# A change to a kernel

A Trainium2 kernel in Tile for eight cores. Each change is traced through the code before it is run; then its result is given, and at the end why.

## The inputs

From the reference program:

~~~python
kernel_name = 'mk_adaln_d1_jaxref_r8_92bda3'
~~~

The reference program's inputs, by name, type and shape, before any split over the cores:

~~~text
L0_attn_x: bfloat16 [4, 1024, 128]
L0_attn_Wq: bfloat16 [128, 128]
L0_attn_Wk: bfloat16 [128, 128]
L0_attn_Wv: bfloat16 [128, 128]
L0_attn_Wo: bfloat16 [128, 128]
L0_ffn_rw1: bfloat16 [128, 128]
L0_ffn_rb1: bfloat16 [128]
L0_ffn_rw2: bfloat16 [128, 8]
L0_ffn_rb2: bfloat16 [8]
L0_ffn_we1: bfloat16 [8, 128, 512]
L0_ffn_be1: bfloat16 [8, 512]
L0_ffn_we2: bfloat16 [8, 512, 128]
L0_ffn_be2: bfloat16 [8, 128]
L0_c: bfloat16 [4, 128]
L0_wmod: bfloat16 [128, 768]
~~~

## The kernel

This version passes the check below. Lines that stand in the diff are not repeated here, as marked.

~~~python
# ... lines 1 to 4 stand in the diff
F32 = mybir.dt.float32
F32R = mybir.dt.float32r
BF = mybir.dt.bfloat16
AF = mybir.ActivationFunctionType
# ... lines 9 to 14 stand in the diff
NH = 16
# ... lines 16 to 21 stand in the diff
def _rope_table():
    pos = np.arange(1024, dtype=np.float32)
# ... lines 24 to 65 stand in the diff
        nc.sync.dma_start(out=rw1b[:], in_=ins["L0_ffn_rw1"][:, :])
        rw2b = cst.tile([128, 8], BF, name="rw2b")
        nc.sync.dma_start(out=rw2b[:], in_=ins["L0_ffn_rw2"][:, :])
        rb2b = cst.tile([1, 8], BF, name="rb2b")
        nc.sync.dma_start(out=rb2b[:], in_=ins["L0_ffn_rb2"][:].rearrange("(o d) -> o d", o=1))
        be2b = cst.tile([1, NE, 128], BF, name="be2b")
# ... lines 72 to 345 stand in the diff
~~~

## The check

Each version is built for the chip and then run in the instruction-level simulator with its race detector on. The run must end, and the outputs must be finite and agree with the reference within bounds. A version can fail by a data race, a semaphore race, a deadlock, NaN or inf, wrong values, a read of memory that it has not written, or a refusal by the build. The simulator fills memory that was never written with NaN and refuses most reads of bytes that still belong to an earlier tile. Tile gives a tile its slot at its first write; tiles of one tag take their slots in the order in which the code first writes them, while other ready work may be reordered; a deadlock over slots is found when the kernel is built.

## Change 1, to the kernel above

~~~diff
--- before.py
+++ after.py
@@ -1,4 +1,6 @@
 import math
+from collections import deque
+from contextlib import ExitStack
 import numpy as np
 import concourse.bass as bass
 from concourse import mybir
@@ -9,6 +11,7 @@
 OP = mybir.AluOpType
 AX = mybir.AxisListType
 PSUM = bass.MemoryType.PSUM
+ET = mybir.EngineType
 D = 128
 NT = 8
 NQ = 4
@@ -16,6 +19,8 @@
 HD = 8
 NE = 8
 EPS = 1e-5
+ORDER = (0, 2, 1, 3)
+LEAD = 5
 def input_shard_spec():
     b = ("core_a", "core_b")
     return {"L0_attn_x": (b, None, None), "L0_c": (b, None)}
@@ -24,42 +29,55 @@
     fr = np.exp(np.arange(0, HD, 2, dtype=np.float32) * np.float32(-math.log(10000.0) / HD)).astype(np.float32)
     ang = (pos[:, None] * fr[None, :]).astype(np.float32)
     return np.concatenate([np.cos(ang), -np.sin(ang)], axis=1).astype(np.float32)
+def _const_table():
+    t = np.zeros((128, 132), np.float32)
+    t[:, 0:128] = np.eye(128)
+    r = np.arange(128) // 32
+    t[:, 128] = (r % 2 == 0)
+    t[:, 129] = (r % 2 == 1)
+    t[:, 130] = EPS
+    t[:, 131] = -0.5
+    return t
 def kernel(tc, ins, outs):
     nc = tc.nc
     out = outs[0]
     x, c = ins["L0_attn_x"], ins["L0_c"]
     table = nc.inline_tensor(_rope_table(), name="rope_table")
-    ident_d = nc.inline_tensor(np.eye(128, dtype=np.float32), name="ident_table")
+    const_d = nc.inline_tensor(_const_table(), name="const_table")
     pid = nc.sync.partition_id()
     half = pid % 2
     own0 = half * 512
     oth0 = (1 - half) * 512
-    from contextlib import ExitStack
     with ExitStack() as es:
         cst = es.enter_context(tc.sbuf_pool(name="cst", bufs=1))
         wrk = es.enter_context(tc.sbuf_pool(name="wrk", bufs=2))
-        pex = es.enter_context(tc.tile_pool(name="pex", bufs=2, space=PSUM))
-        pmx = es.enter_context(tc.tile_pool(name="pmx", bufs=1, space=PSUM))
+        pex = es.enter_context(tc.tile_pool(name="pex", bufs=3, space=PSUM))
+        pmx = es.enter_context(tc.tile_pool(name="pmx", bufs=2, space=PSUM))
         pms = es.enter_context(tc.tile_pool(name="pms", bufs=1, space=PSUM))
-        def ex2():
-            return pex.tile([128, 2, 512], F32, tag="ex", name="ex")
+        es.enter_context(tc.manual_schedule(engines={ET.PE, ET.DVE, ET.Activation, ET.Pool}))
+        def ex1(shape=(128, 512), dt=F32):
+            return pex.tile(list(shape), dt, tag="ex", name="ex")
+        def mx2():
+            return pmx.tile([128, 2, 512], F32, tag="mx", name="mx")
+        def ms1(shape, dt=F32):
+            return pms.tile(list(shape), dt, tag="ms", name="ms")
         xt = cst.tile([128, NT, 128], BF, name="xt")
         nc.sync.dma_start(out=xt[:, 0:4, :], in_=x[0, bass.ds(own0, 512), :].rearrange("(t p) d -> p t d", p=128))
         nc.sync.dma_start(out=xt[:, 4:8, :], in_=x[0, bass.ds(oth0, 512), :].rearrange("(t p) d -> p t d", p=128))
-        idf = cst.tile([128, 128], F32, name="idf")
-        nc.scalar.dma_start(out=idf[:], in_=ident_d[:, :])
+        pack = cst.tile([34, 128], BF, name="pack")
+        nc.scalar.dma_start(out=pack[33:34, :], in_=c[:, :])
+        nc.scalar.dma_start(out=pack[0:32, :], in_=ins["L0_ffn_be1"][:, :].rearrange("e (b h) -> (e b) h", h=128))
+        nc.scalar.dma_start(out=pack[32:33, :], in_=ins["L0_ffn_rb1"][:].rearrange("(o d) -> o d", o=1))
+        cf = cst.tile([128, 132], F32, name="cf")
+        nc.gpsimd.dma_start(out=cf[:], in_=const_d[:, :])
+        wmod = cst.tile([128, 768], BF, name="wmod")
+        nc.gpsimd.dma_start(out=wmod[:], in_=ins["L0_wmod"][:, :])
         wqkv = cst.tile([128, 3, 128], BF, name="wqkv")
         for i, n in enumerate(("L0_attn_Wq", "L0_attn_Wk", "L0_attn_Wv")):
             nc.scalar.dma_start(out=wqkv[:, i, :], in_=ins[n][:, :])
-        pack = cst.tile([34, 128], BF, name="pack")
-        nc.gpsimd.dma_start(out=pack[33:34, :], in_=c[:, :])
-        wmod = cst.tile([128, 768], BF, name="wmod")
-        nc.gpsimd.dma_start(out=wmod[:], in_=ins["L0_wmod"][:, :])
         tab = cst.tile([128, NT, 8], F32, name="tab")
         nc.sync.dma_start(out=tab[:, 0:4, :], in_=table[bass.ds(own0, 512), :].rearrange("(t p) d -> p t d", p=128))
         nc.sync.dma_start(out=tab[:, 4:8, :], in_=table[bass.ds(oth0, 512), :].rearrange("(t p) d -> p t d", p=128))
-        nc.sync.dma_start(out=pack[0:32, :], in_=ins["L0_ffn_be1"][:, :].rearrange("e (b h) -> (e b) h", h=128))
-        nc.sync.dma_start(out=pack[32:33, :], in_=ins["L0_ffn_rb1"].unsqueeze(0) if False else ins["L0_ffn_rb1"][:].rearrange("(o d) -> o d", o=1))
         wo = cst.tile([128, 128], BF, name="wo")
         nc.sync.dma_start(out=wo[:], in_=ins["L0_attn_Wo"][:, :])
         rw1b = cst.tile([128, 128], BF, name="rw1b")
@@ -72,274 +90,403 @@
         nc.sync.dma_start(out=be2b[:], in_=ins["L0_ffn_be2"][:, :].rearrange("(o e) d -> o e d", o=1))
         we1 = cst.tile([128, NE, 512], BF, name="we1")
         we2 = cst.tile([128, NE, 4, 128], BF, name="we2")
+        for e in range(NE):
+            nc.sync.dma_start(out=we2[:, e], in_=ins["L0_ffn_we2"][e].rearrange("(b p) d -> p b d", p=128))
         for e0 in (0, 4):
             nc.sync.dma_start(out=we1[:, e0:e0 + 4, :], in_=ins["L0_ffn_we1"][e0:e0 + 4].rearrange("e d h -> d e h"))
-        for e in range(NE):
-            nc.sync.dma_start(out=we2[:, e], in_=ins["L0_ffn_we2"][e].rearrange("(b p) d -> p b d", p=128))
-        idb = cst.tile([128, 128], BF, name="idb")
-        nc.vector.tensor_copy(idb[:], idf[:])
-        KN = cst.tile([128, NT, NH, 32], BF, name="KN")
-        QN = cst.tile([128, NQ, NH, 32], BF, name="QN")
-        nc.gpsimd.memset(KN[:], 0.0)
-        nc.gpsimd.memset(QN[:], 0.0)
-        nc.gpsimd.memset(KN[:, :, :, 24:25], -1.0)
+        idf, maskE, maskO, epsc, nhalf = cf[:, 0:128], cf[:, 128:129], cf[:, 129:130], cf[:, 130:131], cf[:, 131:132]
         V = cst.tile([128, NT, NH, 9], BF, name="V")
-        nc.gpsimd.memset(V[:, :, :, 8:9], 1.0)
+        KN = cst.tile([128, 4, NT, 4, 32], BF, name="KN")
+        QN = cst.tile([128, 4, NQ, 4, 32], BF, name="QN")
+        warm = cst.tile([128, 1], F32, name="warm")
+        nc.vector.memset(warm[:], 0.0)
+        nc.scalar.activation(warm[:], warm[:], AF.Exp)
+        for g in range(4):
+            nc.vector.memset(KN[:, g, :, :, 24:25], -1.0)
+            nc.vector.memset(KN[:, g, :, :, 25:32], 0.0)
+            nc.vector.memset(QN[:, g, :, :, 24:32], 0.0)
+        nc.vector.memset(V[:, :, :, 8:9], 1.0)
         ones = cst.tile([128, 128], F32, name="ones")
         nc.gpsimd.memset(ones[:], 1.0)
         onesb = cst.tile([1, 128], BF, name="onesb")
         nc.gpsimd.memset(onesb[:], 1.0)
-        nhalf = cst.tile([128, 1], F32, name="nhalf")
-        nc.gpsimd.memset(nhalf[:], -0.5)
-        epsc = cst.tile([128, 1], F32, name="epsc")
-        nc.gpsimd.memset(epsc[:], EPS)
-        pkp = pms.tile([128, 34], BF, tag="ms", name="pkp")
+        idb = cst.tile([128, 128], BF, name="idb")
+        nc.scalar.copy(idb[:], idf)
+        pk = cst.tile([128, 34], F32, name="pk")
+        pkp = ms1([128, 34], BF)
         nc.tensor.transpose(pkp[:], pack[:], idb[0:34, 0:34])
-        pk = cst.tile([128, 34], F32, name="pk")
         nc.vector.tensor_copy(pk[:], pkp[:])
         ccol = pk[:, 33:34]
         sc = cst.tile([128, 2], F32, name="sc")
         nc.scalar.activation(sc[:, 0:1], ccol, AF.Tanh, scale=0.5)
+        W = cst.tile([128, 256], F32R, name="W")
+        wps = ex1([128, 3, 128], BF)
+        for i in range(3):
+            nc.tensor.transpose(wps[:, i, :], wqkv[:, i, :], idb[:])
+        st = cst.tile([128, NT, 6], F32, name="st")
+        mv = cst.tile([128, NT, 2], F32, name="mv")
+        rs = cst.tile([128, NT], F32, name="rs")
+        rt = cst.tile([128, NT], F32, name="rt")
+        def stats(t4):
+            s4 = slice(4 * t4, 4 * t4 + 4)
+            for t in range(4 * t4, 4 * t4 + 4):
+                nc.vector.bn_stats(st[:, t, :], xt[:, t, :])
+            for t in range(4 * t4, 4 * t4 + 4):
+                nc.vector.bn_aggr(mv[:, t, :], st[:, t, :])
+            nc.gpsimd.tensor_scalar(rt[:, s4], mv[:, s4, 1], EPS, None, OP.add)
+            nc.gpsimd.tensor_tensor(rs[:, s4], rt[:, s4], nhalf.to_broadcast([128, 4]), OP.pow)
+        stats(0)
         nc.vector.tensor_scalar(sc[:, 0:1], sc[:, 0:1], 1.0, 0.5, OP.add, OP.mult)
         nc.vector.tensor_tensor(sc[:, 1:2], sc[:, 0:1], ccol, OP.mult)
-        wmf = cst.tile([128, 768], F32, name="wmf")
-        nc.gpsimd.tensor_copy(wmf[:], wmod[:])
-        mps = pms.tile([128, 8], F32, tag="ms", name="mps")
+        sch = cst.tile([128, 2], BF, name="sch")
+        nc.vector.tensor_copy(sch[:, 0:1], sc[:, 1:2])
+        nc.vector.tensor_tensor(sch[:, 1:2], sc[:, 1:2], sch[:, 0:1], OP.subtract)
+        mps = ms1([128, 6])
         for m in range(6):
-            nc.tensor.matmul(mps[:, m:m + 1], lhsT=wmf[:, m * 128:(m + 1) * 128], rhs=sc[:, 1:2], start=True, stop=True)
+            for k in range(2):
+                nc.tensor.matmul(mps[:, m:m + 1], lhsT=wmod[:, m * 128:(m + 1) * 128], rhs=sch[:, k:k + 1], start=(k == 0), stop=(k == 1))
         mod = cst.tile([128, 6], F32, name="mod")
-        nc.vector.tensor_copy(mod[:], mps[:, 0:6])
+        nc.vector.tensor_copy(mod[:], mps[:])
         nc.vector.tensor_scalar(mod[:, 1:2], mod[:, 1:2], 1.0, None, OP.add)
         nc.vector.tensor_scalar(mod[:, 4:5], mod[:, 4:5], 1.0, None, OP.add)
-        gm = cst.tile([128, 4], F32, name="gm")
-        for i, m in ((0, 2), (1, 5)):
-            nc.vector.tensor_scalar(gm[:, 2 + i:3 + i], mod[:, m:m + 1], 0.0, 2.0, OP.is_ge, OP.mult)
-            nc.vector.scalar_tensor_tensor(gm[:, i:i + 1], mod[:, m:m + 1], -1.0, mod[:, m:m + 1], OP.mult, OP.max)
-            nc.vector.tensor_scalar(gm[:, i:i + 1], gm[:, i:i + 1], 0.25, None, OP.max)
-            nc.vector.scalar_tensor_tensor(gm[:, i:i + 1], gm[:, 2 + i:3 + i], -1.0, gm[:, i:i + 1], OP.add, OP.mult)
         sa, ca1, sb, cb1 = mod[:, 0:1], mod[:, 1:2], mod[:, 3:4], mod[:, 4:5]
-        ga, gb = gm[:, 0:1], gm[:, 1:2]
-        W = cst.tile([128, 256], F32R, name="W")
-        wps = pmx.tile([128, 3, 128], BF, tag="mx1", name="wps")
-        for i in range(3):
-            nc.tensor.transpose(wps[:, i, :], wqkv[:, i, :], idb[:])
         nc.scalar.mul(W[:, 0:64], wps[:, 0, 0::2], 1.0 / math.sqrt(HD))
         nc.scalar.copy(W[:, 64:128], wps[:, 1, 0::2])
         nc.scalar.copy(W[:, 128:256], wps[:, 2, :])
-        wos = cst.tile([128, 128], BF, name="wos")
-        nc.vector.tensor_scalar(wos[:], wo[:], ga, None, OP.mult)
-        wop = pms.tile([128, 128], BF, tag="ms", name="wop")
-        nc.tensor.transpose(wop[:], wos[:], idb[:])
-        woT = cst.tile([128, 128], BF, name="woT")
-        nc.vector.tensor_copy(woT[:], wop[:])
-        st = cst.tile([128, NT, 6], F32, name="st")
-        mv = cst.tile([128, NT, 2], F32, name="mv")
-        for t in range(NT):
-            nc.vector.bn_stats(st[:, t, :], xt[:, t, :])
-            nc.vector.bn_aggr(mv[:, t, :], st[:, t, :])
-        rs = cst.tile([128, NT], F32, name="rs")
-        nc.scalar.activation(rs[:], mv[:, :, 1], AF.Sqrt, bias=epsc[:])
-        nc.vector.reciprocal(rs[:], rs[:])
         hT = cst.tile([128, NT, 128], F32R, name="hT")
-        for t4 in range(2):
-            tp = pmx.tile([128, 512], F32, tag="mx1", name="tp")
+        def make_h(t4):
+            tp = ex1()
             for t in range(4 * t4, 4 * t4 + 4):
-                xh = wrk.tile([128, 128], F32, tag="xh", name="xh", bufs=4)
+                xh = wrk.tile([128, 128], F32, tag="xh", name="xh", bufs=8)
                 nc.vector.tensor_scalar(xh[:], xt[:, t, :], mv[:, t, 0:1], rs[:, t:t + 1], OP.subtract, OP.mult)
-                nc.tensor.transpose(tp[:, (t % 4) * 128:(t % 4 + 1) * 128], xh[:], idf[:])
+                nc.tensor.transpose(tp[:, (t % 4) * 128:(t % 4 + 1) * 128], xh[:], idf)
             nc.scalar.activation(hT[:, 4 * t4:4 * t4 + 4, :].rearrange("p a b -> p (a b)"), tp[:], AF.Identity, bias=sa, scale=ca1)
-        KT = cst.tile([128, 4, 1024], BF, name="KT")
-        QT = cst.tile([128, 4, 512], BF, name="QT")
         kr = cst.tile([128, NT, NH, 8], F32, name="kr")
         qr = cst.tile([128, NQ, NH, 8], F32, name="qr")
-        for t4 in range(2):
-            pr = ex2()
+        def qkv(t4):
+            pr = mx2()
             prv = pr[:].rearrange("p a (t c) -> p (a t) c", t=2)
             for i in range(4):
                 nc.tensor.matmul(prv[:, i, :], lhsT=hT[:, 4 * t4 + i, :], rhs=W[:], start=True, stop=True)
-            ts = slice(4 * t4, 4 * t4 + 4)
-            def rope(dst, c0):
-                for s in range(4):
-                    tt = 4 * t4 + s
-                    cosb = tab[:, tt, 0:4].unsqueeze(1).to_broadcast([128, NH, 4])
-                    sinb = tab[:, tt, 4:8].unsqueeze(1).to_broadcast([128, NH, 4])
-                    src = prv[:, s, c0:c0 + 64].rearrange("p (h i) -> p h i", i=4)
-                    nc.vector.tensor_tensor(dst[:, tt, :, 0:4], src, cosb, OP.mult)
-                    nc.vector.tensor_tensor(dst[:, tt, :, 4:8], src, sinb, OP.mult)
-            rope(kr, 64)
-            if t4 == 0:
-                rope(qr, 0)
-            for i in range(4):
-                nc.scalar.copy(V[:, 4 * t4 + i, :, 0:8], prv[:, i, 128:256].rearrange("p (h i) -> p h i", i=8))
-        for g in range(4):
+            return prv
+        def rope(prv, dst, c0, t4):
+            s4 = slice(4 * t4, 4 * t4 + 4)
+            src = prv[:, :, c0:c0 + 64].rearrange("p t (h i) -> p t h i", i=4)
+            for i, o in ((0, 0), (4, 4)):
+                cs = tab[:, s4, i:i + 4].unsqueeze(2).to_broadcast([128, 4, NH, 4])
+                nc.vector.tensor_tensor(dst[:, s4, :, o:o + 4], src, cs, OP.mult)
+        def vcopy(prv, t4):
+            nc.scalar.copy(V[:, 4 * t4:4 * t4 + 4, :, 0:8], prv[:, :, 128:256].rearrange("p t (h i) -> p t h i", i=8))
+        make_h(0)
+        stats(1)
+        p0 = qkv(0)
+        make_h(1)
+        rope(p0, kr, 64, 0)
+        rope(p0, qr, 0, 0)
+        p1 = qkv(1)
+        rope(p1, kr, 64, 1)
+        KT = cst.tile([128, 4, 1024], BF, name="KT")
+        QE = cst.tile([128, 4, 512], BF, name="QE")
+        QO = cst.tile([128, 4, 512], BF, name="QO")
+        def split_a(g):
             hs = slice(4 * g, 4 * g + 4)
-            nc.vector.tensor_copy(KN[:, :, hs, 0:8], kr[:, :, hs, :])
-            nc.vector.tensor_tensor(KN[:, :, hs, 8:16], kr[:, :, hs, :], KN[:, :, hs, 0:8], OP.subtract)
-            nc.gpsimd.tensor_copy(KN[:, :, hs, 16:24], KN[:, :, hs, 0:8])
-            nc.vector.tensor_copy(QN[:, :, hs, 0:8], qr[:, :, hs, :])
-            nc.vector.tensor_tensor(QN[:, :, hs, 16:24], qr[:, :, hs, :], QN[:, :, hs, 0:8], OP.subtract)
-            nc.gpsimd.tensor_copy(QN[:, :, hs, 8:16], QN[:, :, hs, 0:8])
-            kp = pmx.tile([128, NT, 128], BF, tag="mx1", name="kp")
+            nc.scalar.copy(QN[:, g, :, :, 0:8], qr[:, :, hs, :])
+            nc.scalar.copy(KN[:, g, :, :, 0:8], kr[:, :, hs, :])
+            nc.gpsimd.tensor_copy(QN[:, g, :, :, 8:16], qr[:, :, hs, :])
+            nc.gpsimd.tensor_copy(KN[:, g, :, :, 16:24], kr[:, :, hs, :])
+        def split_b(g, eng):
+            hs = slice(4 * g, 4 * g + 4)
+            eng.tensor_tensor(QN[:, g, :, :, 16:24], qr[:, :, hs, :], QN[:, g, :, :, 0:8], OP.subtract)
+            eng.tensor_tensor(KN[:, g, :, :, 8:16], kr[:, :, hs, :], KN[:, g, :, :, 0:8], OP.subtract)
+        def trans_q(g, pool=ms1):
+            qp = pool([128, NQ, 128], BF)
+            for t in range(NQ):
+                nc.tensor.transpose(qp[:, t, :], QN[:, g, t].rearrange("p h r -> p (h r)"), idb[:])
+            nc.scalar.mul(QE[:, g, :], qp[:].rearrange("p t k -> p (t k)"), maskE)
+            nc.scalar.mul(QO[:, g, :], qp[:].rearrange("p t k -> p (t k)"), maskO)
+        def trans_k(g, pool=ms1):
+            kp = pool([128, NT, 128], BF)
             for t in range(NT):
-                nc.tensor.transpose(kp[:, t, :], KN[:, t, hs, :].rearrange("p h r -> p (h r)"), idb[:])
+                nc.tensor.transpose(kp[:, t, :], KN[:, g, t].rearrange("p h r -> p (h r)"), idb[:])
             nc.scalar.copy(KT[:, g, :], kp[:].rearrange("p t k -> p (t k)"))
-            qp = pmx.tile([128, NQ, 128], BF, tag="mx1", name="qp")
-            for t in range(NQ):
-                nc.tensor.transpose(qp[:, t, :], QN[:, t, hs, :].rearrange("p h r -> p (h r)"), idb[:])
-            nc.scalar.copy(QT[:, g, :], qp[:].rearrange("p t k -> p (t k)"))
-        Mall = cst.tile([128, 16, 8], F32, name="Mall")
-        Mf = Mall[:].rearrange("p u i -> p (u i)")
-        ctx = cst.tile([128, NQ, NH, 8], BF, name="ctx")
-        blocks = [(u, hf, j) for u in range(16) for hf in range(2) for j in range(4)]
-        done = 0
-        def s_block(dst, u, hf, j):
-            qt, g = divmod(u, 4)
-            r = slice(32 * j, 32 * j + 24)
-            nc.tensor.matmul(dst, lhsT=QT[r, g, qt * 128:(qt + 1) * 128], rhs=KT[r, g, hf * 512:(hf + 1) * 512], start=True, stop=True)
-        pos = 0
-        nxt = 2
-        for u in range(16):
-            qt, g = divmod(u, 4)
-            while pos < (u + 1) * 8:
-                n = min(nxt, 128 - pos)
-                if nxt == 2:
-                    mx = pmx.tile([128, 2, 512], F32, tag="mx2", name="mx")
-                    for i in range(n):
-                        s_block(mx[:, i, :], *blocks[pos + i])
-                    nc.vector.tensor_reduce(Mf[:, pos:pos + n], mx[:, 0:n, :], AX.X, OP.max)
-                else:
-                    mx = pmx.tile([128, 512], F32, tag="mx1", name="mx")
-                    s_block(mx[:], *blocks[pos])
-                    nc.vector.tensor_reduce(Mf[:, pos:pos + 1], mx[:], AX.X, OP.max)
-                pos += n
-                nxt = 3 - nxt
-            mrow = wrk.tile([128, 4], BF, tag="mrow", name="mrow", bufs=4)
-            nc.vector.tensor_tensor(mrow[:], Mall[:, u, 0:4], Mall[:, u, 4:8], OP.max)
-            for j in range(4):
-                nc.sync.dma_start(out=QT[32 * j + 24:32 * j + 25, g, qt * 128:(qt + 1) * 128], in_=mrow[:, j:j + 1])
-            ct = pms.tile([128, 4, 9], F32, tag="ms", name="ct")
-            for jp in range(2):
-                for hf in range(2):
-                    ex = ex2()
-                    exv = ex[:].rearrange("p a (t q) -> p a t q", q=128)
-                    for kt in range(4):
-                        for a in range(2):
-                            j = 2 * jp + a
-                            r = slice(32 * j, 32 * j + 25)
-                            k0 = (4 * hf + kt) * 128
-                            nc.tensor.matmul(exv[:, a, kt, :], lhsT=KT[r, g, k0:k0 + 128], rhs=QT[r, g, qt * 128:(qt + 1) * 128], start=True, stop=True)
-                    P = wrk.tile([128, 2, 4, 128], BF, tag="P", name="P", bufs=6)
-                    nc.scalar.activation(P[:].rearrange("p a t q -> p (a t q)"), ex[:].rearrange("p a t -> p (a t)"), AF.Exp)
-                    for a in range(2):
-                        j = 2 * jp + a
-                        for kt in range(4):
-                            first = (jp, hf, a, kt) == (0, 0, 0, 0)
-                            nc.tensor.matmul(ct[:, j, :], lhsT=P[:, a, kt, :], rhs=V[:, 4 * hf + kt, 4 * g + j, :], start=first, stop=(hf == 1 and kt == 3), skip_group_check=True)
-            rl = wrk.tile([128, 4], F32, tag="rl", name="rl")
-            nc.vector.reciprocal(rl[:], ct[:, :, 8])
-            nc.vector.tensor_tensor(ctx[:, qt, 4 * g:4 * g + 4, :], ct[:, :, 0:8], rl[:].unsqueeze(2).to_broadcast([128, 4, 8]), OP.mult)
+        split_a(0)
+        split_b(0, nc.vector)
+        trans_q(0, ex1)
+        trans_k(0, ex1)
+        vcopy(p0, 0)
+        vcopy(p1, 1)
+        gm = cst.tile([128, 6], F32, name="gm")
+        ga, gb = gm[:, 0:1], gm[:, 1:2]
+        gbcb, gbsb = gm[:, 4:5], gm[:, 5:6]
+        woT = cst.tile([128, 128], BF, name="woT")
+        wos = cst.tile([128, 128], BF, name="wos")
+        rb1h = cst.tile([128, 1], F32, name="rb1h")
+        rw1 = cst.tile([128, 128], F32, name="rw1")
+        rw2 = cst.tile([128, 8], F32, name="rw2")
+        rb2 = cst.tile([1, 8], F32, name="rb2")
+        dg = cst.tile([128, 3, 128], F32, name="dg")
+        GB = cst.tile([128, 3, 128], F32, name="GB")
+        w2s = cst.tile([128, NE, 4, 128], BF, name="w2s")
+        be2s = cst.tile([1, NE, 128], BF, name="be2s")
         be1T = pk[:, 0:32]
         rb1 = pk[:, 32:33]
-        rb1h = cst.tile([128, 1], F32, name="rb1h")
-        nc.vector.tensor_scalar(rb1h[:], rb1, 0.5, None, OP.mult)
-        rw1 = cst.tile([128, 128], F32, name="rw1")
-        nc.gpsimd.tensor_copy(rw1[:], rw1b[:])
-        rw2 = cst.tile([128, 8], F32, name="rw2")
-        nc.gpsimd.tensor_scalar(rw2[:], rw2b[:], 0.5, None, OP.mult)
-        rb2 = cst.tile([1, 8], F32, name="rb2")
-        nc.gpsimd.tensor_copy(rb2[:], rb2b[:])
-        dgf = cst.tile([128, 128], F32, name="dgf")
-        nc.vector.tensor_scalar(dgf[:], idf[:], gb, None, OP.mult)
-        dgp = pms.tile([128, 128], F32, tag="ms", name="dgp")
-        nc.tensor.matmul(dgp[:], lhsT=ones[:], rhs=dgf[:], start=True, stop=True)
-        gbB = cst.tile([128, 128], F32, name="gbB")
-        nc.vector.tensor_copy(gbB[:], dgp[:])
-        w2s = cst.tile([128, NE, 4, 128], BF, name="w2s")
-        be2s = cst.tile([1, NE, 128], BF, name="be2s")
-        for e in range(NE):
-            nc.gpsimd.tensor_tensor(w2s[:, e], we2[:, e], gbB[:].unsqueeze(1).to_broadcast([128, 4, 128]), OP.mult)
-        nc.gpsimd.tensor_tensor(be2s[:], be2b[:], gbB[0:1, :].unsqueeze(1).to_broadcast([1, NE, 128]), OP.mult)
+        def gates():
+            for i, m in ((0, 2), (1, 5)):
+                nc.vector.tensor_scalar(gm[:, 2 + i:3 + i], mod[:, m:m + 1], 0.0, 2.0, OP.is_ge, OP.mult)
+                nc.vector.scalar_tensor_tensor(gm[:, i:i + 1], mod[:, m:m + 1], -1.0, mod[:, m:m + 1], OP.mult, OP.max)
+                nc.vector.tensor_scalar(gm[:, i:i + 1], gm[:, i:i + 1], 0.25, None, OP.max)
+                nc.vector.scalar_tensor_tensor(gm[:, i:i + 1], gm[:, 2 + i:3 + i], -1.0, gm[:, i:i + 1], OP.add, OP.mult)
+            nc.gpsimd.tensor_tensor(gbcb, gb, cb1, OP.mult)
+            nc.gpsimd.tensor_tensor(gbsb, gb, sb, OP.mult)
+            nc.gpsimd.tensor_scalar(rb1h[:], rb1, 0.5, None, OP.mult)
+            nc.gpsimd.tensor_scalar(wos[:], wo[:], ga, None, OP.mult)
+            for i, s in enumerate((gb, gbcb, gbsb)):
+                nc.gpsimd.tensor_scalar(dg[:, i, :], idf, s, None, OP.mult)
+            nc.gpsimd.tensor_copy(rw1[:], rw1b[:])
+            nc.gpsimd.tensor_scalar(rw2[:], rw2b[:], 0.5, None, OP.mult)
+            nc.gpsimd.tensor_copy(rb2[:], rb2b[:])
+        def wo_t():
+            wop = ms1([128, 128], BF)
+            nc.tensor.transpose(wop[:], wos[:], idb[:])
+            nc.scalar.copy(woT[:], wop[:])
+        def gb_rows():
+            gp = ms1([128, 384])
+            nc.tensor.matmul(gp[:], lhsT=ones[:], rhs=dg[:].rearrange("p a b -> p (a b)"), start=True, stop=True)
+            nc.scalar.copy(GB[:].rearrange("p a b -> p (a b)"), gp[:])
+        def w2_scale(e):
+            nc.gpsimd.tensor_tensor(w2s[:, e], we2[:, e], GB[:, 0, :].unsqueeze(1).to_broadcast([128, 4, 128]), OP.mult)
+            if e == NE - 1:
+                nc.gpsimd.tensor_tensor(be2s[:], be2b[:], GB[0:1, 0, :].unsqueeze(1).to_broadcast([1, NE, 128]), OP.mult)
+        ctx = cst.tile([128, NQ, NH, 8], BF, name="ctx")
         x1 = cst.tile([128, NQ, 128], F32, name="x1")
         h2T = cst.tile([128, 512], F32, name="h2T")
         h2b = cst.tile([128, 512], BF, name="h2b")
         wts = cst.tile([128, NQ, 8], F32, name="wts")
-        for qt in range(NQ):
-            q0 = qt * 128
-            cp = pms.tile([128, 128], BF, tag="ms", name="cp")
-            nc.tensor.transpose(cp[:], ctx[:, qt].rearrange("p h i -> p (h i)"), idb[:])
-            cT = wrk.tile([128, 128], BF, tag="cT", name="cT")
-            nc.vector.tensor_copy(cT[:], cp[:])
-            ap_ = pms.tile([128, 128], F32, tag="ms", name="ap_")
-            nc.tensor.matmul(ap_[:], lhsT=cT[:], rhs=woT[:], start=True, stop=True)
-            nc.vector.tensor_tensor(x1[:, qt, :], ap_[:], xt[:, qt, :], OP.add)
-            st2 = wrk.tile([128, 8], F32, tag="st2", name="st2")
-            nc.vector.bn_stats(st2[:, 0:6], x1[:, qt, :])
-            nc.vector.bn_aggr(st2[:, 6:8], st2[:, 0:6])
-            r2 = wrk.tile([128, 2], F32, tag="r2", name="r2")
-            nc.gpsimd.tensor_scalar(r2[:, 0:1], st2[:, 7:8], EPS, None, OP.add)
-            nc.gpsimd.tensor_tensor(r2[:, 1:2], r2[:, 0:1], nhalf[:], OP.pow)
-            xh2 = wrk.tile([128, 128], F32, tag="xh2", name="xh2")
-            nc.vector.tensor_scalar(xh2[:], x1[:, qt, :], st2[:, 6:7], r2[:, 1:2], OP.subtract, OP.mult)
-            hp = pms.tile([128, 128], F32, tag="ms", name="hp")
-            nc.tensor.transpose(hp[:], xh2[:], idf[:])
-            nc.scalar.activation(h2T[:, q0:q0 + 128], hp[:], AF.Identity, bias=sb, scale=cb1)
-            nc.gpsimd.tensor_copy(h2b[:, q0:q0 + 128], h2T[:, q0:q0 + 128])
-            zp = pms.tile([128, 128], F32, tag="ms", name="zp")
-            nc.tensor.matmul(zp[:], lhsT=rw1[:], rhs=h2T[:, q0:q0 + 128], start=True, stop=True)
-            th = wrk.tile([128, 128], F32, tag="th", name="th")
-            nc.scalar.activation(th[:], zp[:], AF.Tanh, bias=rb1h[:], scale=0.5)
-            zb = wrk.tile([128, 128], F32, tag="zb", name="zb")
-            nc.vector.tensor_scalar(zb[:], zp[:], rb1, None, OP.add)
-            sz = wrk.tile([128, 128], F32, tag="sz", name="sz")
-            nc.vector.scalar_tensor_tensor(sz[:], th[:], 1.0, zb[:], OP.add, OP.mult)
-            lp = pms.tile([128, 8], F32, tag="ms", name="lp")
-            nc.tensor.matmul(lp[:], lhsT=sz[:], rhs=rw2[:], start=True, stop=False)
-            nc.tensor.matmul(lp[:], lhsT=ones[0:1, :], rhs=rb2[:], start=False, stop=True)
-            lg = wrk.tile([128, 8], F32, tag="lg", name="lg")
-            nc.vector.tensor_copy(lg[:], lp[:])
-            tm = wrk.tile([128, 8], F32, tag="tm", name="tm")
-            nc.vector.max(tm[:], lg[:])
-            sh = wrk.tile([128, 8], F32, tag="sh", name="sh")
-            nc.vector.tensor_scalar(sh[:], lg[:], tm[:, 0:1], None, OP.subtract)
-            ew = wrk.tile([128, 8], F32, tag="ew", name="ew")
-            nc.scalar.activation(ew[:], sh[:], AF.Exp)
-            em = wrk.tile([128, 8], F32, tag="em", name="em")
-            sm = wrk.tile([128, 1], F32, tag="sm", name="sm")
-            nc.vector.scalar_tensor_tensor(em[:], lg[:], tm[:, 1:2], ew[:], OP.is_ge, OP.mult, accum_out=sm[:])
-            rsm = wrk.tile([128, 1], F32, tag="rsm", name="rsm")
-            nc.vector.reciprocal(rsm[:], sm[:])
-            nc.vector.tensor_scalar(wts[:, qt, :], em[:], rsm[:], None, OP.mult)
         acc = cst.tile([128, NQ, 128], F32, name="acc")
         fin = cst.tile([128, NQ, 128], BF, name="fin")
-        for qt in range(NQ):
-            bp = pms.tile([128, 128], F32, tag="ms", name="bp")
-            nc.tensor.matmul(bp[:], lhsT=h2T[:, qt * 128:(qt + 1) * 128], rhs=dgf[:], start=True, stop=True)
-            nc.vector.tensor_tensor(acc[:, qt, :], bp[:], x1[:, qt, :], OP.add)
-        hS = cst.tile([128, NE, 4, 512], BF, name="hS")
-        for e4 in range(2):
-            for e in range(4 * e4, 4 * e4 + 4):
-                for bp2 in range(2):
-                    ex = ex2()
-                    for i in range(2):
-                        b = 2 * bp2 + i
-                        nc.tensor.matmul(ex[:, i, :], lhsT=we1[:, e, b * 128:(b + 1) * 128], rhs=h2b[:], start=True, stop=True)
-                        nc.scalar.activation(hS[:, e, b, :], ex[:, i, :], AF.Silu, bias=be1T[:, 4 * e + b:4 * e + b + 1])
-            for qt in range(NQ):
-                dn = pmx.tile([128, 4, 128], F32, tag="mx1", name="dn")
-                nc.tensor.matmul(dn[:].rearrange("p e d -> p (e d)"), lhsT=onesb[:], rhs=be2s[:, 4 * e4:4 * e4 + 4, :].rearrange("p e d -> p (e d)"), start=True, stop=False, skip_group_check=True)
-                for ei in range(4):
+        def post(qt):
+            q0 = qt * 128
+            d = {}
+            def s1():
+                cp = ms1([128, 128], BF)
+                nc.tensor.transpose(cp[:], ctx[:, qt].rearrange("p h i -> p (h i)"), idb[:])
+                d["cT"] = wrk.tile([128, 128], BF, tag="cT", name="cT")
+                nc.scalar.copy(d["cT"][:], cp[:])
+            def s2():
+                ap_ = ms1([128, 128])
+                nc.tensor.matmul(ap_[:], lhsT=idb[:], rhs=xt[:, qt, :], start=True, stop=False)
+                nc.tensor.matmul(ap_[:], lhsT=d["cT"][:], rhs=woT[:], start=False, stop=True)
+                nc.scalar.copy(x1[:, qt, :], ap_[:])
+                st2 = wrk.tile([128, 8], F32, tag="st2", name="st2")
+                nc.vector.bn_stats(st2[:, 0:6], ap_[:])
+                nc.vector.bn_aggr(st2[:, 6:8], st2[:, 0:6])
+                r2 = wrk.tile([128, 2], F32, tag="r2", name="r2")
+                nc.gpsimd.tensor_scalar(r2[:, 0:1], st2[:, 7:8], EPS, None, OP.add)
+                nc.gpsimd.tensor_tensor(r2[:, 1:2], r2[:, 0:1], nhalf, OP.pow)
+                d["st2"], d["r2"] = st2, r2
+            def s3():
+                xh2 = wrk.tile([128, 128], F32, tag="xh2", name="xh2")
+                nc.vector.tensor_scalar(xh2[:], x1[:, qt, :], d["st2"][:, 6:7], d["r2"][:, 1:2], OP.subtract, OP.mult)
+                hp = ms1([128, 128])
+                nc.tensor.transpose(hp[:], xh2[:], idf)
+                nc.scalar.activation(h2T[:, q0:q0 + 128], hp[:], AF.Identity, bias=sb, scale=cb1)
+                nc.gpsimd.tensor_copy(h2b[:, q0:q0 + 128], h2T[:, q0:q0 + 128])
+                t1 = wrk.tile([128, 128], F32, tag="t1", name="t1")
+                nc.gpsimd.tensor_tensor(t1[:], xh2[:], GB[:, 1, :], OP.mult)
+                nc.gpsimd.tensor_tensor(acc[:, qt, :], x1[:, qt, :], GB[:, 2, :], OP.add)
+                nc.gpsimd.tensor_tensor(acc[:, qt, :], acc[:, qt, :], t1[:], OP.add)
+            def s4():
+                zp = ms1([128, 128])
+                nc.tensor.matmul(zp[:], lhsT=rw1[:], rhs=h2T[:, q0:q0 + 128], start=True, stop=True)
+                th = wrk.tile([128, 128], F32, tag="th", name="th")
+                nc.scalar.activation(th[:], zp[:], AF.Tanh, bias=rb1h[:], scale=0.5)
+                zb = wrk.tile([128, 128], F32, tag="zb", name="zb")
+                nc.scalar.activation(zb[:], zp[:], AF.Identity, bias=rb1)
+                d["th"], d["zb"] = th, zb
+            def s5():
+                sz = wrk.tile([128, 128], F32, tag="sz", name="sz")
+                nc.vector.scalar_tensor_tensor(sz[:], d["th"][:], 1.0, d["zb"][:], OP.add, OP.mult)
+                lp = ms1([128, 8])
+                nc.tensor.matmul(lp[:], lhsT=sz[:], rhs=rw2[:], start=True, stop=False)
+                nc.tensor.matmul(lp[:], lhsT=ones[0:1, :], rhs=rb2[:], start=False, stop=True)
+                lg = wrk.tile([128, 8], F32, tag="lg", name="lg")
+                nc.scalar.copy(lg[:], lp[:])
+                d["lg"] = lg
+            def s6():
+                lg = d["lg"]
+                tm = wrk.tile([128, 8], F32, tag="tm", name="tm")
+                nc.vector.max(tm[:], lg[:])
+                sh = wrk.tile([128, 8], F32, tag="sh", name="sh")
+                nc.vector.tensor_scalar(sh[:], lg[:], tm[:, 0:1], None, OP.subtract)
+                ew = wrk.tile([128, 8], F32, tag="ew", name="ew")
+                nc.scalar.activation(ew[:], sh[:], AF.Exp)
+                d["tm"], d["ew"] = tm, ew
+            def s7():
+                em = wrk.tile([128, 8], F32, tag="em", name="em")
+                sm = wrk.tile([128, 1], F32, tag="sm", name="sm")
+                nc.vector.scalar_tensor_tensor(em[:], d["lg"][:], d["tm"][:, 1:2], d["ew"][:], OP.is_ge, OP.mult, accum_out=sm[:])
+                rsm = wrk.tile([128, 1], F32, tag="rsm", name="rsm")
+                nc.vector.reciprocal(rsm[:], sm[:])
+                nc.vector.tensor_scalar(wts[:, qt, :], em[:], rsm[:], None, OP.mult)
+            return [s1, s2, s3, s4, s5, s6, s7]
+        def down(hS, hsl, qt, e4, parts=1):
+            d = {}
+            def mm(e_lo, e_hi):
+                if e_lo == 0:
+                    d["dn"] = ex1([128, 4, 128])
+                    dn = d["dn"]
+                    nc.tensor.matmul(dn[:].rearrange("p e d -> p (e d)"), lhsT=onesb[:], rhs=be2s[:, 4 * e4:4 * e4 + 4, :].rearrange("p e d -> p (e d)"), start=True, stop=False, skip_group_check=True)
+                dn = d["dn"]
+                for ei in range(e_lo, e_hi):
                     for b in range(4):
-                        nc.tensor.matmul(dn[:, ei, :], lhsT=hS[:, 4 * e4 + ei, b, qt * 128:(qt + 1) * 128], rhs=w2s[:, 4 * e4 + ei, b, :], start=False, stop=(b == 3), skip_group_check=True)
+                        nc.tensor.matmul(dn[:, ei, :], lhsT=hS[:, 4 * e4 + ei, b, hsl], rhs=w2s[:, 4 * e4 + ei, b, :], start=False, stop=(b == 3), skip_group_check=True)
+            def comb():
+                dn = d["dn"]
                 for ei in range(4):
                     e = 4 * e4 + ei
                     dst = fin if e == NE - 1 else acc
                     nc.vector.scalar_tensor_tensor(dst[:, qt, :], dn[:, ei, :], wts[:, qt, e:e + 1], acc[:, qt, :], OP.mult, OP.add)
-        every = cst.tile([128, 8, NQ * 128], BF, name="every")
-        with tc.collective(replica_groups=[list(range(8))], shared_outs=[every[:]], sems=1) as cc:
-            (recv,) = cc.sems
-            cc.remote_dma_broadcast_einops(every[:], fin[:].rearrange("p t d -> p (t d)"), remote_sem=recv, repeat="R p f -> S p R f")
-            cc.wait_inc(recv, 16, acquire=[every[:]])
-        ov = out[:, :, :].rearrange("b (t p) d -> p (b t) d", p=128)
-        ev = every[:].rearrange("p r (t d) -> p (r t) d", d=128)
-        nc.sync.dma_start(out=ov[:, 0:16, :], in_=ev[:, 0:16, :])
-        nc.scalar.dma_start(out=ov[:, 16:32, :], in_=ev[:, 16:32, :])
+            r = [lambda a=a: mm(a, a + 4 // parts) for a in range(0, 4, 4 // parts)]
+            r.append(comb)
+            return r
+        every = cst.tile([128, NQ, 8, 128], BF, name="every")
+        ov = out[:, :, :].rearrange("b (r t p) d -> p t (b r) d", p=128, t=4)
+        def gather(q0, n, eng):
+            for qt in range(q0, q0 + n):
+                with tc.collective(replica_groups=[list(range(8))], shared_outs=[every[:, qt]], sems=1) as cc:
+                    (recv,) = cc.sems
+                    cc.remote_dma_broadcast_einops(every[:, qt], fin[:, qt, :], remote_sem=recv, repeat="R p f -> S p R f")
+                    cc.wait_inc(recv, 16, acquire=[every[:, qt]])
+                eng.dma_start(out=ov[:, qt], in_=every[:, qt])
+        heads = [(u, j) for u in range(16) for j in ORDER]
+        mrow = cst.tile([128, 64], BF, name="mrow")
+        sst = {"blk": 0, "mx": None}
+        def s_step():
+            i = sst["blk"]
+            if i >= 128:
+                return
+            sst["blk"] += 1
+            h, hf = divmod(i, 2)
+            u, j = heads[h]
+            qt, g = divmod(u, 4)
+            if hf == 0:
+                sst["mx"] = mx2()
+            mx = sst["mx"]
+            r = slice(64 * (j // 2), 64 * (j // 2) + 64)
+            Q = QE if j % 2 == 0 else QO
+            nc.tensor.matmul(mx[:, hf, :], lhsT=Q[r, g, qt * 128:(qt + 1) * 128], rhs=KT[r, g, hf * 512:(hf + 1) * 512], start=True, stop=True)
+            if hf == 1:
+                nc.vector.tensor_reduce(mrow[:, h:h + 1], mx[:].rearrange("p a k -> p (a k)"), AX.X, OP.max)
+                row = 32 * j + 24
+                nc.sync.dma_start(out=Q[row:row + 1, g, qt * 128:(qt + 1) * 128], in_=mrow[:, h:h + 1])
+        Ps = {}
+        cts = {}
+        def t_step(i):
+            h, hf = divmod(i, 2)
+            u, j = heads[h]
+            qt, g = divmod(u, 4)
+            r = slice(64 * (j // 2), 64 * (j // 2) + 64)
+            Q = QE if j % 2 == 0 else QO
+            ex = ex1([128, 4, 128])
+            for kt in range(4):
+                k0 = (4 * hf + kt) * 128
+                nc.tensor.matmul(ex[:, kt, :], lhsT=KT[r, g, k0:k0 + 128], rhs=Q[r, g, qt * 128:(qt + 1) * 128], start=True, stop=True)
+            P = wrk.tile([128, 4, 128], BF, tag="P", name="P", bufs=16)
+            nc.scalar.activation(P[:].rearrange("p t q -> p (t q)"), ex[:].rearrange("p t q -> p (t q)"), AF.Exp)
+            Ps[i] = P
+        def pv(i0):
+            u = i0 // 8
+            qt, g = divmod(u, 4)
+            if i0 % 8 == 0:
+                cts[u] = ms1([128, 4, 9])
+            ct = cts[u]
+            for i in range(i0, i0 + 4):
+                h, hf = divmod(i, 2)
+                j = heads[h][1]
+                P = Ps.pop(i)
+                for kt in range(4):
+                    nc.tensor.matmul(ct[:, j, :], lhsT=P[:, kt, :], rhs=V[:, 4 * hf + kt, 4 * g + j, :], start=(i % 8 == 0 and kt == 0), stop=(hf == 1 and kt == 3), skip_group_check=True)
+            if i0 % 8 == 4:
+                rl = wrk.tile([128, 4], F32, tag="rl", name="rl")
+                nc.vector.reciprocal(rl[:], ct[:, :, 8])
+                nc.vector.tensor_tensor(ctx[:, qt, 4 * g:4 * g + 4, :], ct[:, :, 0:8], rl[:].unsqueeze(2).to_broadcast([128, 4, 8]), OP.mult)
+        lead = {1: lambda: split_a(1), 2: lambda: split_b(1, nc.gpsimd), 3: lambda: trans_q(1), 4: lambda: trans_k(1),
+                5: lambda: split_a(2), 6: lambda: split_b(2, nc.gpsimd), 7: lambda: gates(), 8: lambda: trans_q(2), 9: lambda: trans_k(2)}
+        for k in range(2 * LEAD):
+            s_step()
+            if k in lead:
+                lead[k]()
+        bg = deque()
+        fg = deque([lambda: split_a(3), lambda: split_b(3, nc.gpsimd), lambda: trans_q(3), lambda: trans_k(3), wo_t, gb_rows]
+                   + [lambda e=e: w2_scale(e) for e in range(NE)])
+        def moe2():
+            hS = cst.tile([128, NE, 4, 256], BF, name="hS")
+            q = deque()
+            for e in range(NE):
+                for b2 in range(2):
+                    s_step()
+                    ex = ex1([128, 2, 256])
+                    for i in range(2):
+                        b = 2 * b2 + i
+                        nc.tensor.matmul(ex[:, i, :], lhsT=we1[:, e, b * 128:(b + 1) * 128], rhs=h2b[:, 0:256], start=True, stop=True)
+                        nc.scalar.activation(hS[:, e, b, :], ex[:, i, :], AF.Silu, bias=be1T[:, 4 * e + b:4 * e + b + 1])
+                    if q and b2 == 1:
+                        q.popleft()()
+                if e % 4 == 3:
+                    for qt in range(2):
+                        q.extend(down(hS, slice(qt * 128, qt * 128 + 128), qt, e // 4))
+            while q:
+                q.popleft()()
+        NS = 128
+        pvd = 6
+        next_pv = 0
+        moe_done = False
+        for i in range(NS):
+            if not moe_done and next_pv >= 72 and next_pv % 8 == 0 and not bg:
+                moe_done = True
+                moe2()
+                gather(0, 2, nc.sync)
+            s_step()
+            t_step(i)
+            if i - pvd >= next_pv + 3:
+                pv(next_pv)
+                next_pv += 4
+                if next_pv % 8 == 0 and next_pv % 32 == 0:
+                    bg.extend(post(next_pv // 32 - 1))
+            elif next_pv % 8 == 0:
+                if fg and i < 40:
+                    fg.popleft()()
+                elif bg:
+                    bg.popleft()()
+        while next_pv < NS:
+            pv(next_pv)
+            next_pv += 4
+        tail = post(3)
+        def moe1(qt, stages):
+            hS = cst.tile([128, NE, 4, 128], BF, name="hS%d" % qt)
+            q0 = qt * 128
+            for e2 in range(4):
+                up = mx2()
+                for i in range(2):
+                    e = 2 * e2 + i
+                    nc.tensor.matmul(up[:, i, :], lhsT=pack[0:32, :], rhs=idb[0:32, 4 * e:4 * e + 4].unsqueeze(2).to_broadcast([32, 4, 128]), start=True, stop=False, skip_group_check=True)
+                    for b in range(4):
+                        nc.tensor.matmul(up[:, i, b * 128:(b + 1) * 128], lhsT=we1[:, e, b * 128:(b + 1) * 128], rhs=h2b[:, q0:q0 + 128], start=False, stop=(b == 3), skip_group_check=True)
+                nc.scalar.activation(hS[:, 2 * e2:2 * e2 + 2].rearrange("p e b t -> p (e b t)"), up[:].rearrange("p a t -> p (a t)"), AF.Silu)
+                if stages:
+                    stages.popleft()()
+                    if stages:
+                        stages.popleft()()
+            for e4 in range(2):
+                for s in down(hS, slice(0, 128), qt, e4):
+                    s()
+            while stages:
+                stages.popleft()()
+        for s in tail[0:5]:
+            s()
+        tail[5]()
+        tail[6]()
+        moe1(2, deque())
+        gather(2, 1, nc.sync)
+        moe1(3, deque())
+        gather(3, 1, nc.sync)
~~~

### Trace

1. Hunks in order.
- Imports: `deque`, `ExitStack`; new `ET`, `ORDER`, `LEAD`.
- `_const_table`: identity, two masks, EPS and -0.5 in `cf` [128,132].
- Pools: `pex` 3, `pmx` 2, `pms` 1; `tc.manual_schedule` on PE, DVE, Activation, Pool.
- DMAs: `pack`, `cf` and `wmod` change queues; `we2` before `we1`.
- Setup: `KN`/`QN` group-major, `sch` high/low split for `mps`, `stats`, `make_h`, `qkv`, `rope`, split and transpose helpers, `QE`/`QO`.
- `gates`, `wo_t`, `gb_rows`, `w2_scale`; `post` in seven stages; `down`; four gathers on `every[:, qt]`.
- Attention: `s_step`, `t_step`, `pv`, then the interleaved loop, `moe2`, `moe1`.

2. PSUM space. `ex` is at most 512 fp32, one bank, times 3 = 3 banks. `mx` is [128,2,512] fp32, two banks, times 2 = 4. `ms` is one bank (largest `gp` [128,384] fp32, 1536 bytes). The total is 8 of 8. In SBUF `QE`/`QO` take 8 KiB in place of the old 4 KiB `QT`, and `hS` 16+8+8 KiB in place of the old 32 KiB `hS`; the whole stays far under 208 KiB.

3. Can program order starve the single `ms` slot? `pv(i0)` takes `ct` when `i0 % 8 == 0` and last reads it when `i0 % 8 == 4`. Other `ms` users come from `fg` or `bg`, popped only under `elif next_pv % 8 == 0`. At i=9, 9-6 >= 3, so `pv(0)` runs and next_pv=4; at i=10..12 neither branch runs; at i=13 `pv(4)` reads `ct` out. At i=14..16 next_pv=8 and pops happen. `ct` is never open across a stage. Each of `s1`..`s5` reads its `ms` tile inside the same stage. This closes.

4. `mx` slots. `p0` and `p1` fill both; their last readers `vcopy(p0, 0)` and `vcopy(p1, 1)` are written before the first `s_step`. After that one `mx` is open at a time, from `hf == 0` to the reduce. `moe1` takes `mx2` after blk has reached 128. No cycle.

5. `ex` slots in `moe2`. `mm` takes `dn` at the end of e=4; e=5 allocates two more `ex` tiles, then pops `comb`, which reads `dn`. Three slots cover that even under strict rotation. At e=6 and 7 `mm` and `comb` for qt 1 repeat it; the final `while q` alternates. `P` has 16 buffers; at i=9 ten are live, the maximum. No starvation.

6. When does `moe2` start, and are its inputs written? `fg` has 6+8=14 items: nine at i=0..8, three at 14..16, two at 22 and 23, all under i<40. `post(0)` enters after i=37 and empties at i=54. `post(1)` enters after i=69: pops at 70,71,72,78,79,80,86. At i=87 next_pv=80 and `bg` is empty, so `moe2` runs; `wts`, `acc` and `h2b` for qt 0 and 1, `w2s` and `be2s` are all written. `post(2)` enters after i=101 and pops through i=118. The `while` loop finishes `pv(120)` and `pv(124)`; `tail` covers qt 3. `moe1(2)` and `moe1(3)` have their inputs.

7. Are transposes ready for `s_step`? Group 1 starts at blk 8; `trans_k(1)` runs at k=4. Group 2 starts at blk 16 (i=6); `trans_k(2)` runs at k=9. Group 3 starts at blk 24 (i=14); `trans_k(3)` is popped at i=3. All writers precede their readers.

8. `KN` and `QN` initialisation without whole memsets. Columns 0:8, 8:16 and 16:24 are written by splits, 24 and 25:32 by memset (`QN` 24:32 in one). K order is hi, lo, hi; Q order is hi, hi, lo; the dot product is the compensated one. All 32 columns are written before the transpose.

9. Masked queries. For j=1, `r` is 0:64 and `QO` has rows 0:31 zero, rows 32:63 live; the DMA row is 56, where `KT` holds -1. For j=2, `QE` rows 64:128, row 88. The first matmul sees row 24 of the head as zero, so the max is unshifted; `t_step(i)` comes ten blocks later and reads the row after the DMA by a tracked overlap. Shift rounding to bf16 cancels, since numerator and column 8 share it.

10. Row tiles: K=64 matmuls at partitions 0 and 64 may run together. The Trainium skill's PSUM page says different row tiles into one bank at once collide. Each `mx` and `ex` tile receives one head, hence one row tile, and a slot passes on only after its reader. In `ct` every matmul has K=128. In `up`, K=32 at row 0 is followed by K=128, which shares that row group; matmuls complete in program order on TensorE.

11. Accumulation bits. `ct` uses start only at `i % 8 == 0 and kt == 0`; later columns find clear bits and overwrite. `up` and `dn` start over the whole bank, then add. The `mps` columns finish before the next `start` clears bits. Values hold.

12. Is any new operand illegal? GpSimd takes `wos`, `dg`, `w2s`, `t1` and the split subtractions, all SBUF. `bn_stats` and scalar copy both read `ap_`; Tile serialises engines on one bank. `tensor_reduce` writes bf16 `mrow` with max, which accumulates no rounding. `rope` uses three free dims, the shape the old `KN` splits used. The rhs of the `up` bias matmul is [32,4,128] with a zero step against a [128,512] output: 512 elements each. Whether the builder demands equal ranks, the Trainium skill does not say; the counts agree.

13. `up` bias value: sum over k of pack[k,h]·I[k,4e+b] is `be1[e,b,h]`, the column `4 * e + b` used in `moe2`. `acc` is x1 + gbsb + xh2·gbcb, equal to x1 plus gb times the modulated xh2. `gb_rows` precedes `s3`.

14. Gathers. Rank is 2b+r, and "p t (b r) d" merges because the b stride is twice the r stride. Each gather has its own `every[:, qt]` and its own collective; `fin[:, qt]` is complete after e=7. All cores issue four in one order, each waits for 16 as the passing version did. No cross-core cycle appears.

15. Weighing. No slot cycle, unwritten read or value fault appears. The riskiest access is the `Q` row DMA against the masked matmuls; it closes by `t_step` lagging ten blocks behind `s_step` with tracked overlaps. What remains is builder acceptance of the broadcast rhs and bf16 max, and the repeated collectives. The forecast is a pass.

Verdict before the run: it passes the check (chance of passing: 75 in 100).

### Result

The version passed the check.

## Why change 1 passed

A near version read memory that it had not written, or went out of bounds:

~~~text
concourse.bass_interp.WorkerFailure: Worker process crashed during simulation: 1 (exit code 1), 2 (exit code 1), 3 (exit code 1), 4 (exit code 1), 5 (exit code 1), 6 (exit code 1), 7 (exit code 1), 8 (exit code 1)
Worker 1 raised RuntimeError: Attempt to read data for sbuf tensor wts_328 (id: 64) accessed memory that's uninitialized
(The other workers' errors are in this exception's `raised`, and on stderr.)
~~~

From that version to this one:

~~~diff
--- before.py
+++ after.py
@@ -441,6 +441,8 @@
         pvd = 6
         next_pv = 0
+        moe_done = False
         for i in range(NS):
-            if i == 64 + 16:
+            if not moe_done and next_pv >= 72 and next_pv % 8 == 0 and not bg:
+                moe_done = True
                 moe2()
                 gather(0, 2, nc.sync)
~~~

The easiest place to break was the interleaving of `moe2()` with `post(1)`. `pv` at `next_pv` runs at i = `next_pv` + 9, so `post(1)` joins `bg` after i=69 and its stages pop at 70, 71, 72, 78, 79, 80 and 86. The last stage, `s7`, writes `wts[:, 1, :]`.

`moe2` calls `comb`, which reads `wts[:, qt, e:e + 1]` for qt 0 and 1. Tile can order a read only behind a write that the code has already made.

The near version started `moe2` at `if i == 64 + 16:`, before that trip's own pop. Five stages of `post(1)` were then out and `s6` and `s7` still sat in `bg`, so qt 1's weights had no writer. Its message names that tensor: "sbuf tensor wts_328 ... uninitialized". It does not name the reading instruction; likely `comb` for qt 1.

Here `next_pv >= 72 and next_pv % 8 == 0 and not bg` fails at i=78 to 81 because `bg` is not empty. It first holds at the top of i=87, with `next_pv` at 80 and `s7` popped at i=86. The `next_pv >= 72` term keeps the empty `bg` after `post(0)` from starting `moe2` early. The deciding rule, write before first read, comes from the check and the message.

On a chip. No chip run of this version is shown, and a pass in the simulator leaves that open.

The trace in hindsight. The forecast was right. Step 6 decided it: its pop list ending at 86 and the start at i=87 recount correctly, and five pops before i=80 explain the near failure.

Step 1, "`pack`, `cf` and `wmod` change queues": `wmod` is loaded by `nc.gpsimd.dma_start` both before and after, and only its place in the code moves.

Step 2, "largest `gp` [128,384] fp32, 1536 bytes": `kp` from `trans_k` under `ms1` is [128,8,128] bf16, 2048 bytes, still one bank.

Step 3, "Other `ms` users come from `fg` or `bg`, popped only under": `lead`, the setup and `tail` also use `ms`, all outside an open `ct`.

Step 9, "comes ten blocks later", repeated in step 15: `moe2` adds 16 `s_step` calls, so at i=87 the lag is 26.

The pass settles the builder doubts about the broadcast rhs and the bf16 max. Step 15 ranked the `Q` row DMA riskiest; the near run points to step 6.

To carry over. When stages are popped from a queue inside a software-interleaved loop, count the trip at which the last stage is issued and check that a consumer's start condition tests for that, as `not bg` does, instead of a fixed trip number.
